# Raw multi-engine kernel for reversed-decay linear attention fused with a lookup-table SiLU feed-forward: LUT weight build, fp16 hi/lo splits, per-group pipeline and its semaphores

A Trainium2 kernel in raw Bass, reviewed for correctness before it was run.

## The reference

~~~python
import numpy as np
import jax
import jax.numpy as jnp
def _softmax(x, axis=-1):
    return jax.nn.softmax(x, axis=axis)
def _gelu(x):
    return jax.nn.gelu(x, approximate=True)
def _silu(x):
    return jax.nn.silu(x)
def _sigmoid(x):
    return jax.nn.sigmoid(x)
def _layernorm(x, axis=-1, eps=1e-05):
    m = jnp.mean(x, axis=axis, keepdims=True)
    v = jnp.var(x, axis=axis, keepdims=True)
    return (x - m) / jnp.sqrt(v + eps)
def _scatter_add(tgt, idx, src, axis=0):
    return tgt.at[idx].add(src)
def _segment_sum(src, seg, n):
    return jax.ops.segment_sum(src, seg, n)
kernel_name = 'mk_recurrent_d1_jaxref_r4_18acc3'
def setup_inputs(seed: int=0):
    np.random.seed(seed)
    _w = jnp.asarray
    def _L0_attn_setup():
        import jax, jax.numpy as jnp
        import numpy as np
        B, T, V, D = (4, 512, 512, 128)
        key = jax.random.key(seed)
        ks = jax.random.split(key, 8)
        x = jax.random.normal(ks[0], (B, T, V), dtype=jnp.float32)
        Wq = 0.02 * jax.random.normal(ks[1], (V, D), dtype=jnp.float32)
        Wk = 0.02 * jax.random.normal(ks[2], (3, V, D), dtype=jnp.float32)
        Wv = 0.02 * jax.random.normal(ks[3], (3, V, D), dtype=jnp.float32)
        Wo = 0.02 * jax.random.normal(ks[4], (D, V), dtype=jnp.float32)
        Wg = 0.02 * jax.random.normal(ks[5], (V, 3), dtype=jnp.float32)
        decay_logits = jnp.array([0.0, 3.0, 5.0], dtype=jnp.float32)
        out_scale = jnp.float32(0.1)
        return {'x': x, 'Wq': Wq, 'Wk': Wk, 'Wv': Wv, 'Wo': Wo, 'Wg': Wg, 'decay_logits': decay_logits, 'out_scale': out_scale}
    _L0_attn_in = _L0_attn_setup()
    def _L0_ffn_setup():
        import jax, jax.numpy as jnp
        import numpy as np
        HIDDEN = 512
        INTER = 1376
        LUT_SIZE = 16
        def _ghost_linear(x, idx, lut):
            w = lut[idx]
            return jnp.einsum('bsh,oh->bso', x, w)
        key = jax.random.key(seed)
        k_x, k_lut, k_g, k_u, k_d = jax.random.split(key, 5)
        x = jax.random.normal(k_x, (2, 1024, HIDDEN), dtype=jnp.float32)
        lut = jax.random.normal(k_lut, (LUT_SIZE,), dtype=jnp.float32) * 0.02
        gate_idx = jax.random.randint(k_g, (INTER, HIDDEN), 0, LUT_SIZE, dtype=jnp.int32)
        up_idx = jax.random.randint(k_u, (INTER, HIDDEN), 0, LUT_SIZE, dtype=jnp.int32)
        down_idx = jax.random.randint(k_d, (HIDDEN, INTER), 0, LUT_SIZE, dtype=jnp.int32)
        return {'x': x, 'lut': lut, 'gate_idx': gate_idx, 'up_idx': up_idx, 'down_idx': down_idx}
    _L0_ffn_in = _L0_ffn_setup()
    _d = {'L0_attn_x': _L0_attn_in['x'], 'L0_attn_Wq': _L0_attn_in['Wq'], 'L0_attn_Wk': _L0_attn_in['Wk'], 'L0_attn_Wv': _L0_attn_in['Wv'], 'L0_attn_Wo': _L0_attn_in['Wo'], 'L0_attn_Wg': _L0_attn_in['Wg'], 'L0_attn_decay_logits': _L0_attn_in['decay_logits'], 'L0_attn_out_scale': _L0_attn_in['out_scale'], 'L0_ffn_lut': _L0_ffn_in['lut'], 'L0_ffn_gate_idx': _L0_ffn_in['gate_idx'], 'L0_ffn_up_idx': _L0_ffn_in['up_idx'], 'L0_ffn_down_idx': _L0_ffn_in['down_idx']}
    _x0 = _d['L0_attn_x']
    _d['L0_attn_x'] = jax.random.normal(jax.random.fold_in(jax.random.key(seed), 1), (8, 1024, 512), dtype=_x0.dtype)
    del _x0
    return _d
def reference(L0_attn_x, L0_attn_Wq, L0_attn_Wk, L0_attn_Wv, L0_attn_Wo, L0_attn_Wg, L0_attn_decay_logits, L0_attn_out_scale, L0_ffn_lut, L0_ffn_gate_idx, L0_ffn_up_idx, L0_ffn_down_idx):
    def _L0_attn_ref(x, Wq, Wk, Wv, Wo, Wg, decay_logits, out_scale):
        import jax, jax.numpy as jnp
        import numpy as np
        B, T, V, D = (4, 512, 512, 128)
        Tn = x.shape[1]
        q = x @ Wq
        gate = jax.nn.softmax(x @ Wg, axis=-1)
        pos = jnp.arange(Tn)
        diff = pos[None, :] - pos[:, None]
        causal = (diff > 0).astype(x.dtype)
        expn = jnp.maximum(diff - 1, 0).astype(x.dtype)
        blended = jnp.zeros(q.shape, dtype=x.dtype)
        for i in range(3):
            k = x @ Wk[i]
            v = x @ Wv[i]
            decay = jax.nn.sigmoid(decay_logits[i])
            w = decay ** expn * causal
            scores = jnp.einsum('btd,bsd->bts', q, k) * w[None]
            retrieved = jnp.einsum('bts,bsd->btd', scores, v)
            blended = blended + gate[..., i:i + 1] * retrieved
        return blended @ Wo * out_scale
    def _L0_ffn_ref(x, lut, gate_idx, up_idx, down_idx):
        import jax, jax.numpy as jnp
        import numpy as np
        HIDDEN = 512
        INTER = 1376
        LUT_SIZE = 16
        def _ghost_linear(x, idx, lut):
            w = lut[idx]
            return jnp.einsum('bsh,oh->bso', x, w)
        gate = _ghost_linear(x, gate_idx, lut)
        up = _ghost_linear(x, up_idx, lut)
        h = jax.nn.silu(gate) * up
        return _ghost_linear(h, down_idx, lut)
    x = L0_attn_x
    xn = _layernorm(x, axis=-1)
    s = _L0_attn_ref(xn, L0_attn_Wq, L0_attn_Wk, L0_attn_Wv, L0_attn_Wo, L0_attn_Wg, L0_attn_decay_logits, L0_attn_out_scale)
    g = _silu(_L0_ffn_ref(xn, L0_ffn_lut, L0_ffn_gate_idx, L0_ffn_up_idx, L0_ffn_down_idx))
    x = x + s * g
    return x
_drawn_inputs = setup_inputs
def setup_inputs(seed=0):
    import zlib
    import numpy as np
    out = dict(_drawn_inputs(seed))
    spreads = {}
    factors = {}
    for name, (base, spread) in spreads.items():
        noise = np.random.default_rng([zlib.crc32(name.encode()), seed]).standard_normal(out[name].shape)
        drawn = base * np.exp(spread * noise) if base else spread * noise
        out[name] = jnp.asarray(drawn.astype(out[name].dtype))
    for name, factor in factors.items():
        out[name] = (out[name] * factor).astype(out[name].dtype)
    return out
~~~

## The kernel

A first version; none has passed the check yet.

The kernel computes `x + s*g` over 8 batches of 1024 tokens. It first expands the index matrices into resident fp16 high and low weight parts, using one-hot matmuls against the 16-entry table. It then runs groups of 512 tokens from the end of each batch towards its start, carrying a decayed key-value state per head, so that the strictly-future attention becomes a chunked recurrence. Attention work and the next group's normalisation and transposes are interleaved with the feed-forward chunks. fp16 hi/lo products with power-of-two scales keep near-fp32 accuracy, and every ordering is written by hand with semaphores.

~~~python
from contextlib import ExitStack
import concourse.bass as bass
from concourse import mybir
ALU = mybir.AluOpType
ACT = mybir.ActivationFunctionType
AX = mybir.AxisListType
F32 = mybir.dt.float32
F16 = mybir.dt.float16
I32 = mybir.dt.int32
RMAX = bass.bass_isa.ReduceOp.max
P = 128
BANK = 512
GT = 4
GRP = GT * P
NLUT = 16
CG = 4
QR = P // CG
XP = 10
WP = 8
HP = -(5 + 2 * WP + XP)
def attention_ffn_kernel(nc, x, idx, lut, wq, wk, wv, wo, wg, decay_logits, out_scale, out):
    NTOK, V = x.shape
    D = wq.shape[1]
    NH = wk.shape[0]
    KC = V // P
    F = 1376
    FC = -(-F // P)
    FM = [min(P, F - m * P) for m in range(FC)]
    T = 1024
    NB = NTOK // T
    GPB = T // GRP
    assert GPB == 2 and KC == 4 and D == P and V == BANK and NH == 3
    NBLK = idx.shape[0]
    W_UP, W_DOWN = KC * F, 2 * KC * F
    UNR = 3
    assert NBLK % UNR == 0 and NBLK * BANK >= W_DOWN + FC * V
    QKV = (1 + 2 * NH) * D + NH
    CK, CV, CGT = D, (1 + NH) * D, (1 + 2 * NH) * D
    HD = NH * D
    with ExitStack() as ctx:
        def sb(name, shape, dt):
            return ctx.enter_context(nc.sbuf_tensor(name, shape, dt))
        def ps(name, dt=F32):
            return ctx.enter_context(nc.psum_tensor(name, [P, BANK], dt))
        def sem(name):
            return ctx.enter_context(nc.semaphore(name))
        w_hi = sb("w_hi", [P, NBLK * BANK], F16)
        w_lo = sb("w_lo", [P, NBLK * BANK], F16)
        a_hi = sb("a_hi", [P, KC, QKV], F16)
        a_lo = sb("a_lo", [P, KC, QKV], F16)
        wo_sb = sb("wo_sb", [P, V], F32)
        x_sb = sb("x_sb", [P, 2, GT, V], F32)
        xhat = sb("xhat", [P, GT, V], F32)
        xt_hi = sb("xt_hi", [P, 2, KC, GRP], F16)
        xt_lo = sb("xt_lo", [P, 2, KC, GRP], F16)
        n_qk, n_v = (1 + NH) * GRP, GT * HD
        attn = sb("attn", [P, n_qk + 2 * n_v], F32)
        qk = attn[:, 0:n_qk].rearrange("p (j t) -> p j t", j=1 + NH)
        v_sb = attn[:, n_qk:n_qk + n_v].rearrange("p (t c) -> p t c", t=GT)
        vb_sb = attn[:, n_qk + n_v:n_qk + 2 * n_v].rearrange("p (t c) -> p t c", t=GT)
        state = sb("state", [P, HD], F32)
        faded = sb("faded", [P, HD], F32)
        mixed = sb("mixed", [P, 2, D], F32)
        ident = sb("ident", [P, P], F32)
        mask = sb("mask", [P, NH, P], F32)
        fade_s = sb("fade_s", [P, NH, P], F32)
        fade_t = sb("fade_t", [P, NH], F32)
        fade_tile = sb("fade_tile", [P, NH, P], F32)
        decay = sb("decay", [P, NH], F32)
        dlog = sb("dlog", [P, NH], F32)
        oscale = sb("oscale", [P, 1], F32)
        nhalf = sb("nhalf", [P, GT], F32)
        amax = sb("amax", [P, 5], F32)
        gmax = sb("gmax", [P, 5], F32)
        ebits = sb("ebits", [P, 5], I32)
        up_e = sb("up_e", [P, 5], I32)
        down_e = sb("down_e", [P, 5], I32)
        hf_e = sb("hf_e", [P, 2], I32)
        scale_up = sb("scale_up", [P, 5], I32)
        scale_down = sb("scale_down", [P, 5], I32)
        scale_hf = sb("scale_hf", [P, 2], I32)
        stats = sb("stats", [P, GT, 6], F32)
        moments = sb("moments", [P, GT, 2], F32)
        var = sb("var", [P, GT], F32)
        rstd = sb("rstd", [P, GT], F32)
        logit = sb("logit", [P, GT, NH], F32)
        lmax = sb("lmax", [P, GT], F32)
        lsub = sb("lsub", [P, GT, NH], F32)
        lth = sb("lth", [P, GT, NH], F32)
        lnum = sb("lnum", [P, GT, NH], F32)
        lden = sb("lden", [P, GT, NH], F32)
        lrec = sb("lrec", [P, GT, NH], F32)
        lexp = sb("lexp", [P, GT, NH], F32)
        lsum = sb("lsum", [P, GT], F32)
        lrs = sb("lrs", [P, GT], F32)
        gate = sb("gate", [P, GT, NH], F32)
        gate_t = sb("gate_t", [P, GT, NH], F32)
        lutrow = sb("lutrow", [P, NLUT], F32)
        lutcol = sb("lutcol", [P, CG], F32)
        lut_sc = sb("lut_sc", [P, CG], F32)
        lut_hi = sb("lut_hi", [P, CG], F16)
        lut_hi32 = sb("lut_hi32", [P, CG], F32)
        lut_lo32 = sb("lut_lo32", [P, CG], F32)
        pidx = sb("pidx", [P, 1], I32)
        pquad = sb("pquad", [P, 1], I32)
        code = sb("code", [P, CG], F32)
        eye4 = sb("eye4", [P, CG, QR], F32)
        eye = sb("eye", [P, QR], F32)
        pick_hi = sb("pick_hi", [P, CG, QR], F16)
        pick_lo = sb("pick_lo", [P, CG, QR], F16)
        HB = FC * GRP * 2
        sizes = dict(h_hi=HB, h_lo=HB, sg=2 * 2048, h32=2 * 2048, g=2 * 2048, y1=2 * 2048, y=GT * 2048,
                     bl=GRP * 4, kn=2 * HD * 4, pr=2 * HD * 4)
        build = UNR * CG * CG * BANK * 2
        region = sb("region", [P, max(sum(sizes.values()), build) // 4], F32)
        at = {}
        pos = 0
        for k, n in sizes.items():
            at[k] = region[:, pos // 4:(pos + n) // 4]
            pos += n
        h_hi = at["h_hi"].bitcast(F16).rearrange("p (m t) -> p m t", m=FC)
        h_lo = at["h_lo"].bitcast(F16).rearrange("p (m t) -> p m t", m=FC)
        sg = at["sg"].rearrange("p (b t) -> p b t", b=2)
        h32 = at["h32"].rearrange("p (b t) -> p b t", b=2)
        g_sb = at["g"].rearrange("p (b t) -> p b t", b=2)
        y1 = at["y1"].rearrange("p (b t) -> p b t", b=2)
        y_sb = at["y"].rearrange("p (b t) -> p b t", b=GT)
        blend_t = at["bl"].rearrange("p (b t) -> p b t", b=GT)
        k_nat = at["kn"].rearrange("p (b t) -> p b t", b=2)
        probs = at["pr"].rearrange("p (b h t) -> p b h t", b=2, h=NH)
        n_oh = UNR * CG * CG * BANK // 2
        onehot = region[:, 0:n_oh].bitcast(F16).rearrange("p (u j q c) -> p u j q c", u=UNR, j=CG, q=CG)
        a32 = attn[:, 0:KC * QKV].rearrange("p (k c) -> p k c", k=KC)
        n_ix = CG * BANK // 2
        spare = x_sb[:, 1].rearrange("p t v -> p (t v)")
        codes = [c.bitcast(F16).rearrange("p (q c) -> p q c", q=CG)
                 for c in (attn[:, KC * QKV:KC * QKV + n_ix], spare[:, 0:n_ix], spare[:, n_ix:2 * n_ix])]
        G = [ps("G0"), ps("G1")]
        U = [ps("U0"), ps("U1")]
        B = [ps("B0"), ps("B1"), ps("B2"), ps("B3")]
        LUHI = [G[0], G[1], B[0]]
        LULO = [U[0], U[1], B[1]]
        s_x = [sem("x_in0"), sem("x_in1")]
        s_y = [sem(f"y_out{t}") for t in range(GT)]
        s_idx = [sem(f"codes_in{u}") for u in range(UNR)]
        s_w = sem("qkv_in")
        s_wo = sem("wo_in")
        s_small = sem("small_in")
        s_const = sem("const_ready")
        s_cstep = sem("const_step")
        s_init = sem("init_step")
        s_amax = sem("amax_ready")
        s_gmax = sem("gmax_ready")
        s_scale = sem("scales_ready")
        s_dec = sem("decay_step")
        s_pow = sem("power_step")
        s_pick = sem("pick_ready")
        s_lhi = sem("lut_step")
        s_ahi = sem("a_hi_ready")
        s_alo = sem("a_lo_ready")
        s_oh = sem("onehot_ready")
        s_lu = sem("lookup_done")
        s_wst = sem("w_stored")
        s_bn = sem("bn_done")
        s_mv = sem("moments_done")
        s_var = sem("var_done")
        s_rstd = sem("rstd_done")
        s_xh = sem("xhat_ready")
        s_xt = sem("xt_in_psum")
        s_xhi = sem("xt_hi_ready")
        s_xlo = sem("xt_lo_ready")
        s_pqk = sem("qk_in_psum")
        s_qk = sem("qk_ready")
        s_pv = sem("v_in_psum")
        s_v = sem("v_ready")
        s_lg = sem("logits_ready")
        s_vb = sem("vb_ready")
        s_sm = sem("softmax_step")
        s_th = sem("tanh_ready")
        s_pkn = sem("k_nat_in_psum")
        s_kn = sem("k_nat_ready")
        s_psc = sem("scores_in_psum")
        s_pr = sem("probs_ready")
        s_pat = sem("retrieved_in_psum")
        s_mix = sem("mix_step")
        s_pu = sem("update_in_psum")
        s_fade = sem("state_faded")
        s_st = sem("state_ready")
        s_pbl = sem("blend_in_psum")
        s_bl = sem("blend_ready")
        s_pg = sem("gate_in_psum")
        s_pup = sem("up_in_psum")
        s_sg = sem("silu_ready")
        s_h = sem("h_ready")
        s_hhi = sem("h_hi_ready")
        s_hlo = sem("h_lo_ready")
        s_pf = sem("ffn_in_psum")
        s_pso = sem("attn_in_psum")
        s_g = sem("g_ready")
        s_y1 = sem("product_ready")
        s_yr = sem("y_ready")
        x_v = x.rearrange("(n t p) v -> n p t v", t=GT, p=P)
        out_v = out.rearrange("(n t p) v -> n p t v", t=GT, p=P)
        f_up = scale_up[:, :].bitcast(F32)
        f_down = scale_down[:, :].bitcast(F32)
        f_hf = scale_hf[:, :].bitcast(F32)
        SCORES = {0: 3, 2: 2, 4: 1, 6: 0}
        RETRIEVE = {1: 3, 3: 2, 5: 1, 7: 0}
        BLEND = {2: 3, 4: 2, 6: 1, 8: 0}
        NEXT_T = {2: 0, 4: 1, 6: 2, 8: 3}
        PARTS = ((0, CK), (CK, CV), (CV, CGT), (CGT, QKV))
        NSM = 10
        NMIX = 2 * NH
        def row_group(i, g):
            return i * GPB + (GPB - 1 - g)
        block = ctx.enter_context(nc.Block())
        @block.sync
        def _(sp):
            sp.dma_start(lutrow[:, :], lut.partition_broadcast(P)).then_inc(s_small, 16)
            for c in range(CG):
                src = lut.rearrange("(j c) -> c j", c=CG)[c]
                sp.dma_start(lutcol[QR * c:QR * (c + 1), :], src.partition_broadcast(QR),
                             allow_slow_non_contiguous=True).then_inc(s_small, 16)
            sp.dma_start(dlog[:, :], decay_logits.partition_broadcast(P)).then_inc(s_small, 16)
            sp.dma_start(oscale[:, :], out_scale.partition_broadcast(P)).then_inc(s_small, 16)
            sp.dma_start(x_sb[:, 0], x_v[row_group(0, 0)]).then_inc(s_x[0], 16)
            sp.dma_start(a32[:, :, 0:D], wq.rearrange("(c p) d -> p c d", p=P)).then_inc(s_w, 16)
            for h in range(NH):
                sp.dma_start(a32[:, :, CK + h * D:CK + (h + 1) * D],
                             wk[h].rearrange("(c p) d -> p c d", p=P)).then_inc(s_w, 16)
                sp.dma_start(a32[:, :, CV + h * D:CV + (h + 1) * D],
                             wv[h].rearrange("(c p) d -> p c d", p=P)).then_inc(s_w, 16)
            sp.dma_start(a32[:, :, CGT:QKV], wg.rearrange("(c p) d -> p c d", p=P)).then_inc(s_w, 16)
            sp.dma_start(wo_sb[:, :], wo).then_inc(s_wo, 16)
            sp.wait_ge(s_oh, CG * NBLK)
            def group(i, g, last):
                gi = i * GPB + g
                if not last:
                    sp.wait_ge(s_yr, gi * GT)
                    nxt = row_group(i + (g + 1) // GPB, (g + 1) % GPB)
                    sp.dma_start(x_sb[:, 1 - g], x_v[nxt]).then_inc(s_x[1 - g], 16)
                for t in range(GT):
                    sp.wait_ge(s_yr, gi * GT + t + 1)
                    sp.dma_start(out_v[row_group(i, g)][:, t], y_sb[:, t]).then_inc(s_y[t], 16)
            with sp.Fori(0, NB - 1) as i:
                for g in range(GPB):
                    group(i, g, False)
            for g in range(GPB):
                group(NB - 1, g, g == GPB - 1)
            for t in range(GT):
                sp.wait_ge(s_y[t], 16 * NB * GPB)
        @block.gpsimd
        def _(pool):
            def load_codes(b):
                u = b % UNR
                if b >= UNR:
                    pool.wait_ge(s_oh, CG * (b - UNR + 1))
                rows = idx[b].rearrange("p q c -> p (q c)").unsqueeze(0).broadcast_to([CG, QR, CG * BANK])
                pool.dma_start(codes[u].rearrange("p q c -> p (q c)"), rows).then_inc(s_idx[u], 16)
            for b in range(UNR):
                load_codes(b)
            nc.gpsimd.iota(pidx[:, :], pattern=[[0, 1]], base=0, channel_multiplier=1).then_inc(s_const, 1)
            nc.gpsimd.memset(eye4[:, :, :], 0.0).then_inc(s_cstep, 1)
            nc.gpsimd.memset(ident[:, :], 0.0).then_inc(s_cstep, 1)
            pool.wait_ge(s_cstep, 2)
            nc.gpsimd.affine_select(out=eye4[:, :, :], in_=eye4[:, :, :], compare_op=ALU.not_equal, fill=1.0, base=0,
                                    pattern=[[-QR, CG], [-1, QR]], channel_multiplier=1).then_inc(s_const, 1)
            nc.gpsimd.affine_select(out=ident[:, :], in_=ident[:, :], compare_op=ALU.not_equal, fill=1.0, base=0,
                                    pattern=[[-1, P]], channel_multiplier=1).then_inc(s_const, 1)
            nc.gpsimd.memset(nhalf[:, :], -0.5).then_inc(s_cstep, 1)
            pool.wait_ge(s_amax, 5)
            nc.gpsimd.partition_all_reduce(gmax[:, 0:5], amax[:, 0:5], P, RMAX).then_inc(s_gmax, 1)
            pool.wait_ge(s_cstep, 3)
            pool.wait_ge(s_var, 2)
            nc.gpsimd.tensor_tensor(rstd[:, :], var[:, :], nhalf[:, :], ALU.pow).then_inc(s_rstd, 1)
            for b in range(UNR, 2 * UNR):
                load_codes(b)
            nc.gpsimd.iota(fade_s[:, :, :], pattern=[[0, NH], [0, P]], base=0, channel_multiplier=1,
                           allow_small_or_imprecise_dtypes=True).then_inc(s_cstep, 1)
            nc.gpsimd.iota(fade_t[:, :], pattern=[[0, NH]], base=P - 1, channel_multiplier=-1,
                           allow_small_or_imprecise_dtypes=True).then_inc(s_cstep, 1)
            nc.gpsimd.memset(fade_tile[:, :, :], float(P)).then_inc(s_cstep, 1)
            nc.gpsimd.iota(mask[:, :, :], pattern=[[0, NH], [-1, P]], base=-1, channel_multiplier=1,
                           allow_small_or_imprecise_dtypes=True).then_inc(s_cstep, 1)
            pool.wait_ge(s_cstep, 7)
            nc.gpsimd.tensor_scalar(mask[:, :, :], mask[:, :, :], 0.0, None, ALU.max).then_inc(s_cstep, 1)
            pool.wait_ge(s_dec, 3)
            pool.wait_ge(s_cstep, 8)
            wide = decay[:, :].unsqueeze(2).broadcast_to([P, NH, P])
            for n, m in enumerate((mask, fade_s, fade_tile)):
                nc.gpsimd.tensor_tensor(m[:, :, :], wide, m[:, :, :], ALU.pow).then_inc(s_pow, 1)
            nc.gpsimd.tensor_tensor(fade_t[:, :], decay[:, :], fade_t[:, :], ALU.pow).then_inc(s_pow, 1)
            pool.wait_ge(s_pow, 4)
            nc.gpsimd.affine_select(out=mask[:, :, :], in_=mask[:, :, :], compare_op=ALU.is_gt, fill=0.0, base=0,
                                    pattern=[[0, NH], [-1, P]], channel_multiplier=1).then_inc(s_pow, 1)
            for b in range(2 * UNR, NBLK):
                load_codes(b)
            pool.wait_ge(s_scale, 3)
            for n, (a, b) in enumerate(PARTS):
                pool.wait_ge(s_ahi, 2 * n + 2)
                nc.gpsimd.tensor_tensor(a_lo[:, :, a:b], a32[:, :, a:b], a_hi[:, :, a:b],
                                        ALU.subtract).then_inc(s_alo, 1)
            def group(i, g):
                gi = i * GPB + g
                pool.wait_ge(s_var, 2 * gi + 4)
                nc.gpsimd.tensor_tensor(rstd[:, :], var[:, :], nhalf[:, :], ALU.pow).then_inc(s_rstd, 1)
            with pool.Fori(0, NB - 1) as i:
                for g in range(GPB):
                    group(i, g)
            group(NB - 1, 0)
        @block.scalar
        def _(act):
            act.wait_ge(s_small, 16 * (CG + 3))
            nc.scalar.activation(decay[:, :], dlog[:, :], ACT.Exp, scale=-1.0).then_inc(s_dec, 1)
            def xt_high(par, t, n):
                act.wait_ge(s_xt, n)
                nc.scalar.activation(xt_hi[:, par, :, t * P:(t + 1) * P],
                                     B[2][:, :].rearrange("p (k c) -> p k c", k=KC), ACT.Copy).then_inc(s_xhi, 1)
            for t in range(GT):
                xt_high(0, t, t + 1)
            def a_high():
                act.wait_ge(s_w, 16 * (2 + 2 * NH))
                act.wait_ge(s_scale, 3)
                for n, (a, b) in enumerate(PARTS):
                    nc.scalar.activation(a32[:, :, a:b], a32[:, :, a:b], ACT.Copy,
                                         scale=f_up[:, n:n + 1]).then_inc(s_ahi, 1)
                    act.wait_ge(s_ahi, 2 * n + 1)
                    nc.scalar.activation(a_hi[:, :, a:b], a32[:, :, a:b], ACT.Copy).then_inc(s_ahi, 1)
            def store(i, u):
                b = i * UNR + u
                col = bass.ds(b * BANK, BANK)
                act.wait_ge(s_lu, b + 1)
                nc.scalar.activation(w_hi[:, col], LUHI[u][:, :], ACT.Copy).then_inc(s_wst, 1)
                nc.scalar.activation(w_lo[:, col], LULO[u][:, :], ACT.Copy).then_inc(s_wst, 1)
            with act.Fori(0, NBLK // UNR) as i:
                for u in range(UNR):
                    store(i, u)
            a_high()
            def group(i, g, last):
                gi = i * GPB + g
                for j in range(1 + NH):
                    act.wait_ge(s_pqk, gi * (1 + NH) + j + 1)
                    n = min(j, 1)
                    nc.scalar.activation(qk[:, j], B[j % 2][:, :], ACT.Copy,
                                         scale=f_down[:, n:n + 1]).then_inc(s_qk, 1)
                for t in range(GT):
                    act.wait_ge(s_pv, gi * GT + t + 1)
                    nc.scalar.activation(v_sb[:, t], B[2 + t % 2][:, 0:HD], ACT.Copy,
                                         scale=f_down[:, 2:3]).then_inc(s_v, 1)
                    nc.scalar.activation(logit[:, t], B[2 + t % 2][:, HD:HD + NH], ACT.Copy,
                                         scale=f_down[:, 3:4]).then_inc(s_lg, 1)
                act.wait_ge(s_sm, gi * NSM + 2)
                nc.scalar.activation(lth[:, :, :], lsub[:, :, :], ACT.Tanh, scale=0.5).then_inc(s_th, 1)
                for m in range(FC):
                    M = FM[m]
                    act.wait_ge(s_pg, gi * FC + m + 1)
                    if m >= 2:
                        act.wait_ge(s_h, gi * FC + m - 1)
                    nc.scalar.activation(sg[0:M, m % 2], G[m % 2][0:M, :], ACT.Silu,
                                         scale=f_down[0:M, 4:5]).then_inc(s_sg, 1)
                    act.wait_ge(s_h, gi * FC + m + 1)
                    nc.scalar.activation(h_hi[0:M, m], h32[0:M, m % 2], ACT.Copy).then_inc(s_hhi, 1)
                    if m in SCORES:
                        n = m // 2
                        act.wait_ge(s_pkn, gi * GT + n + 1)
                        nc.scalar.activation(k_nat[:, n % 2], B[0][:, 0:HD], ACT.Copy).then_inc(s_kn, 1)
                    if m in NEXT_T and not last:
                        xt_high(1 - g, NEXT_T[m], gi * GT + GT + NEXT_T[m] + 1)
                    if m in BLEND:
                        act.wait_ge(s_pbl, gi * GT + m // 2)
                        nc.scalar.activation(blend_t[:, BLEND[m]], B[3][:, 0:P], ACT.Copy).then_inc(s_bl, 1)
                for t in range(GT):
                    act.wait_ge(s_pf, gi * GT + t + 1)
                    if t >= 2:
                        act.wait_ge(s_y1, gi * GT + t - 1)
                    nc.scalar.activation(g_sb[:, t % 2], G[(t + 1) % 2][:, :], ACT.Silu,
                                         scale=f_hf[:, 1:2]).then_inc(s_g, 1)
            with act.Fori(0, NB - 1) as i:
                for g in range(GPB):
                    group(i, g, False)
            for g in range(GPB):
                group(NB - 1, g, g == GPB - 1)
        @block.vector
        def _(dve):
            V_ = nc.vector
            init = [0]
            def step(ins):
                init[0] += 1
                ins.then_inc(s_init, 1)
                dve.wait_ge(s_init, init[0])
            def norm(par, loads, gi, t0=0):
                def aggregate(t):
                    V_.bn_aggr(moments[:, t], stats[:, t]).then_inc(s_mv, 1)
                def variance(a, b):
                    V_.tensor_scalar(var[:, a:b], moments[:, a:b, 1], 1e-5, 2.0 ** (-2 * XP), ALU.add,
                                     ALU.mult).then_inc(s_var, 1)
                n0 = gi * GT
                dve.wait_ge(s_x[par], loads)
                for t in range(GT):
                    if t >= 2:
                        dve.wait_ge(s_bn, n0 + t - 1)
                    V_.bn_stats(stats[:, t], x_sb[:, par, t]).then_inc(s_bn, 1)
                    if t >= 2:
                        aggregate(t - 2)
                dve.wait_ge(s_bn, n0 + GT)
                dve.wait_ge(s_mv, n0 + 2)
                variance(0, 2)
                aggregate(2)
                aggregate(3)
                dve.wait_ge(s_mv, n0 + GT)
                variance(2, 4)
            def xhat_tile(par, gi, t):
                if t == 0:
                    dve.wait_ge(s_rstd, gi + 1)
                V_.tensor_scalar(xhat[:, t], x_sb[:, par, t], moments[:, t, 0:1], rstd[:, t:t + 1],
                                 ALU.subtract, ALU.mult).then_inc(s_xh, 1)
            def xt_low(par, t, n):
                dve.wait_ge(s_xhi, n)
                V_.tensor_tensor(xt_lo[:, par, :, t * P:(t + 1) * P],
                                 B[2][:, :].rearrange("p (k c) -> p k c", k=KC),
                                 xt_hi[:, par, :, t * P:(t + 1) * P], ALU.subtract).then_inc(s_xlo, 1)
            def compare(i, u, first):
                b = i * UNR + u
                dve.wait_ge(s_idx[u], 16 * i + 16)
                if not first:
                    dve.wait_ge(s_lu, b - UNR + 1)
                for j in range(CG):
                    V_.tensor_scalar(onehot[:, u, j], codes[u], code[:, j:j + 1], None,
                                     ALU.is_equal).then_inc(s_oh, 1)
            dve.wait_ge(s_const, 1)
            step(V_.tensor_scalar(pquad[:, :], pidx[:, :], 5, None, ALU.logical_shift_right))
            for j in range(CG):
                ins = V_.tensor_scalar(code[:, j:j + 1], pquad[:, :], float(CG * j), None, ALU.add)
                ins.then_inc(s_init, 1)
                init[0] += 1
            dve.wait_ge(s_init, init[0])
            dve.wait_ge(s_small, 16 * (CG + 3))
            V_.tensor_reduce(amax[:, 4:5], lutrow[:, :], AX.X, ALU.max, apply_absolute_value=True).then_inc(s_amax, 1)
            dve.wait_ge(s_w, 16 * (2 + 2 * NH))
            for n, (a, b) in enumerate(PARTS):
                V_.tensor_reduce(amax[:, n:n + 1], a32[:, :, a:b], AX.XY, ALU.max,
                                 apply_absolute_value=True).then_inc(s_amax, 1)
            dve.wait_ge(s_dec, 1)
            V_.tensor_scalar(decay[:, :], decay[:, :], 1.0, None, ALU.add).then_inc(s_dec, 1)
            dve.wait_ge(s_dec, 2)
            V_.reciprocal(decay[:, :], decay[:, :]).then_inc(s_dec, 1)
            norm(0, 16, 0)
            for u in range(UNR):
                compare(0, u, True)
            dve.wait_ge(s_gmax, 1)
            step(V_.tensor_scalar(ebits[:, :], gmax[:, :].bitcast(I32), 23, None, ALU.logical_shift_right))
            step(V_.tensor_scalar(ebits[:, 0:4], ebits[:, 0:4], 40.0, 200.0, ALU.max, ALU.min))
            step(V_.tensor_scalar(ebits[:, 4:5], ebits[:, 4:5], 90.0, 165.0, ALU.max, ALU.min))
            step(V_.tensor_scalar(up_e[:, :], ebits[:, :], -1.0, 254.0 + WP, ALU.mult, ALU.add))
            step(V_.tensor_scalar(down_e[:, :], ebits[:, :], float(-WP - XP), None, ALU.add))
            step(V_.tensor_scalar(hf_e[:, 0:1], ebits[:, 4:5], -1.0, 254.0 + WP + HP, ALU.mult, ALU.add))
            step(V_.tensor_scalar(hf_e[:, 1:2], ebits[:, 4:5], 3.0, 127.0 - 3 * 127 - 3 * WP - XP - HP,
                                  ALU.mult, ALU.add))
            V_.tensor_scalar(scale_up[:, :], up_e[:, :], 23, None, ALU.logical_shift_left).then_inc(s_scale, 1)
            V_.tensor_scalar(scale_down[:, :], down_e[:, :], 23, None, ALU.logical_shift_left).then_inc(s_scale, 1)
            V_.tensor_scalar(scale_hf[:, :], hf_e[:, :], 23, None, ALU.logical_shift_left).then_inc(s_scale, 1)
            dve.wait_ge(s_scale, 3)
            step(V_.tensor_scalar(lut_sc[:, :], lutcol[:, :], f_up[:, 4:5], None, ALU.mult))
            step(V_.tensor_copy(lut_hi[:, :], lut_sc[:, :]))
            step(V_.tensor_copy(lut_hi32[:, :], lut_hi[:, :]))
            step(V_.tensor_tensor(lut_lo32[:, :], lut_sc[:, :], lut_hi32[:, :], ALU.subtract))
            dve.wait_ge(s_const, 3)
            step(V_.tensor_reduce(eye[:, :], eye4[:, :, :].rearrange("p a c -> p c a"), AX.X, ALU.add))
            for j in range(CG):
                V_.tensor_scalar(pick_hi[:, j], eye[:, :], lut_hi32[:, j:j + 1], None, ALU.mult).then_inc(s_pick, 1)
                V_.tensor_scalar(pick_lo[:, j], eye[:, :], lut_lo32[:, j:j + 1], None, ALU.mult).then_inc(s_pick, 1)
            for t in range(GT):
                xhat_tile(0, 0, t)
            for t in range(GT):
                xt_low(0, t, t + 1)
            with dve.Fori(1, NBLK // UNR) as i:
                for u in range(UNR):
                    compare(i, u, False)
            def softmax(gi):
                n0 = gi * NSM
                wide = lambda ap: ap[:, :].unsqueeze(2).broadcast_to([P, GT, NH])
                dve.wait_ge(s_lg, gi * GT + GT)
                V_.tensor_reduce(lmax[:, :], logit[:, :, :], AX.X, ALU.max).then_inc(s_sm, 1)
                dve.wait_ge(s_sm, n0 + 1)
                V_.tensor_tensor(lsub[:, :, :], logit[:, :, :], wide(lmax), ALU.subtract).then_inc(s_sm, 1)
                dve.wait_ge(s_th, gi + 1)
                V_.tensor_scalar(lnum[:, :, :], lth[:, :, :], 1.0, None, ALU.add).then_inc(s_sm, 1)
                V_.tensor_scalar(lden[:, :, :], lth[:, :, :], -1.0, 1.0, ALU.mult, ALU.add).then_inc(s_sm, 1)
                dve.wait_ge(s_sm, n0 + 4)
                V_.reciprocal(lrec[:, :, :], lden[:, :, :]).then_inc(s_sm, 1)
                dve.wait_ge(s_sm, n0 + 5)
                V_.tensor_tensor(lexp[:, :, :], lnum[:, :, :], lrec[:, :, :], ALU.mult).then_inc(s_sm, 1)
                dve.wait_ge(s_sm, n0 + 6)
                V_.tensor_reduce(lsum[:, :], lexp[:, :, :], AX.X, ALU.add).then_inc(s_sm, 1)
                dve.wait_ge(s_sm, n0 + 7)
                V_.reciprocal(lrs[:, :], lsum[:, :]).then_inc(s_sm, 1)
                dve.wait_ge(s_sm, n0 + 8)
                V_.tensor_tensor(gate[:, :, :], lexp[:, :, :], wide(lrs), ALU.mult).then_inc(s_sm, 1)
                dve.wait_ge(s_sm, n0 + 9)
                V_.tensor_tensor(gate_t[:, :, :], gate[:, :, :],
                                 fade_t[:, :].unsqueeze(1).broadcast_to([P, GT, NH]), ALU.mult).then_inc(s_sm, 1)
            def mix(gi, g, n, t):
                c0 = (gi * GT + n) * NMIX
                dve.wait_ge(s_pat, gi * GT + n + 1)
                if n == 0:
                    dve.wait_ge(s_sm, gi * NSM + NSM)
                acc = mixed[:, n % 2]
                V_.tensor_scalar(acc, B[3][:, 0:D], gate[:, t, 0:1], None, ALU.mult).then_inc(s_mix, 1)
                for h in range(1, NH):
                    dve.wait_ge(s_mix, c0 + h)
                    V_.scalar_tensor_tensor(out=acc, in0=B[3][:, h * D:(h + 1) * D], scalar=gate[:, t, h:h + 1],
                                            in1=acc, op0=ALU.mult, op1=ALU.add).then_inc(s_mix, 1)
                for h in range(NH):
                    dve.wait_ge(s_mix, c0 + NH + h)
                    V_.scalar_tensor_tensor(out=acc, in0=B[2][:, h * D:(h + 1) * D], scalar=gate_t[:, t, h:h + 1],
                                            in1=acc, op0=ALU.mult, op1=ALU.add).then_inc(s_mix, 1)
            def update_state(i, g, n):
                if n == GT - 1 and g == GPB - 1:
                    dve.wait_ge(s_pat, (i * GPB + g) * GT + n + 1)
                    V_.memset(state[:, :], 0.0).then_inc(s_st, 1)
                    return
                k = i * (GPB * GT - 1) + g * GT + n
                dve.wait_ge(s_st, i * GPB * GT + g * GT + n + 1)
                V_.tensor_tensor(faded[:, :], state[:, :], fade_tile[:, :, :].rearrange("p h c -> p (h c)"),
                                 ALU.mult).then_inc(s_fade, 1)
                dve.wait_ge(s_fade, k + 1)
                dve.wait_ge(s_pu, k + 1)
                V_.tensor_tensor(state[:, :], B[0][:, 0:HD], faded[:, :], ALU.add).then_inc(s_st, 1)
            def group(i, g, last):
                gi = i * GPB + g
                for t in range(GT):
                    dve.wait_ge(s_v, gi * GT + t + 1)
                    V_.tensor_tensor(vb_sb[:, t], v_sb[:, t], fade_s[:, :, :].rearrange("p h c -> p (h c)"),
                                     ALU.mult).then_inc(s_vb, 1)
                softmax(gi)
                if not last:
                    norm(1 - g, 16 * (i + g) + 16, gi + 1)
                    for t in range(GT):
                        xhat_tile(1 - g, gi + 1, t)
                def low(m):
                    M = FM[m]
                    dve.wait_ge(s_hhi, gi * FC + m + 1)
                    V_.tensor_tensor(h_lo[0:M, m], h32[0:M, m % 2], h_hi[0:M, m], ALU.subtract).then_inc(s_hlo, 1)
                for m in range(FC):
                    M = FM[m]
                    dve.wait_ge(s_sg, gi * FC + m + 1)
                    dve.wait_ge(s_pup, gi * FC + m + 1)
                    if m >= 2:
                        dve.wait_ge(s_hlo, gi * FC + m - 1)
                    V_.scalar_tensor_tensor(out=h32[0:M, m % 2], in0=sg[0:M, m % 2], scalar=f_hf[0:M, 0:1],
                                            in1=U[m % 2][0:M, :], op0=ALU.mult, op1=ALU.mult).then_inc(s_h, 1)
                    if m:
                        low(m - 1)
                    if m in SCORES:
                        n = m // 2
                        dve.wait_ge(s_psc, gi * GT + n + 1)
                        V_.tensor_tensor(probs[:, n % 2].rearrange("p h c -> p (h c)"), B[1][:, 0:HD],
                                         mask[:, :, :].rearrange("p h c -> p (h c)"), ALU.mult).then_inc(s_pr, 1)
                    if m in NEXT_T and not last:
                        xt_low(1 - g, NEXT_T[m], gi * GT + GT + NEXT_T[m] + 1)
                    if m in RETRIEVE:
                        mix(gi, g, m // 2, RETRIEVE[m])
                        update_state(i, g, m // 2)
                low(FC - 1)
                for t in range(GT):
                    dve.wait_ge(s_g, gi * GT + t + 1)
                    dve.wait_ge(s_pso, gi * GT + t + 1)
                    dve.wait_ge(s_yr, gi * GT + max(t - 1, 0))
                    V_.scalar_tensor_tensor(out=y1[:, t % 2], in0=U[(t + 1) % 2][:, :], scalar=oscale[:, 0:1],
                                            in1=g_sb[:, t % 2], op0=ALU.mult, op1=ALU.mult).then_inc(s_y1, 1)
                    dve.wait_ge(s_y1, gi * GT + t + 1)
                    dve.wait_ge(s_y[t], gi * 16)
                    V_.tensor_tensor(y_sb[:, t], y1[:, t % 2], x_sb[:, g, t], ALU.add).then_inc(s_yr, 1)
            dve.wait_ge(s_pow, 5)
            V_.memset(state[:, :], 0.0).then_inc(s_st, 1)
            with dve.Fori(0, NB - 1) as i:
                for g in range(GPB):
                    group(i, g, False)
            for g in range(GPB):
                group(NB - 1, g, g == GPB - 1)
        @block.tensor
        def _(pe):
            T_ = nc.tensor
            def x_transposes(t, n):
                pe.wait_ge(s_xh, n)
                for k in range(KC):
                    ins = T_.transpose(B[2][:, k * P:(k + 1) * P], xhat[:, t, k * P:(k + 1) * P], ident[:, :])
                ins.then_inc(s_xt, 1)
            pe.wait_ge(s_const, 3)
            for t in range(GT):
                if t:
                    pe.wait_ge(s_xlo, t)
                x_transposes(t, t + 1)
            def look_up(i, u, first):
                b = i * UNR + u
                if not first:
                    pe.wait_ge(s_wst, 2 * (b - UNR + 1))
                for j in range(CG):
                    pe.wait_ge(s_oh, b * CG + j + 1)
                    for pick, bank in ((pick_hi, LUHI[u]), (pick_lo, LULO[u])):
                        for q in range(CG):
                            ins = T_.matmul(bank[QR * q:QR * (q + 1), :], pick[:, j], onehot[:, u, j, q],
                                            start=(j == 0), stop=(j == CG - 1))
                ins.then_inc(s_lu, 1)
            pe.wait_ge(s_pick, 2 * CG)
            for u in range(UNR):
                look_up(0, u, True)
            with pe.Fori(1, NBLK // UNR) as i:
                for u in range(UNR):
                    look_up(i, u, False)
            def three(bank, pairs, cols, M=P):
                n = 0
                for k, (sh, sl, mh, ml) in enumerate(pairs):
                    for a, b in ((sh, mh), (sh, ml), (sl, mh)):
                        ins = T_.matmul(bank[0:M, 0:cols], a, b, start=(n == 0), stop=(n == 3 * len(pairs) - 1))
                        n += 1
                return ins
            def scores(gi, g, n, t):
                cols = slice(t * P, (t + 1) * P)
                if n == 0:
                    pe.wait_ge(s_qk, gi * (1 + NH) + 1 + NH)
                else:
                    pe.wait_ge(s_st, gi * GT + n + 1)
                for h in range(NH):
                    ins = T_.transpose(B[0][:, h * D:(h + 1) * D], qk[:, 1 + h, cols], ident[:, :])
                ins.then_inc(s_pkn, 1)
                if n:
                    pe.wait_ge(s_pr, gi * GT + n)
                for h in range(NH):
                    ins = T_.matmul(B[1][:, h * D:(h + 1) * D], qk[:, 1 + h, cols], qk[:, 0, cols],
                                    start=True, stop=True)
                ins.then_inc(s_psc, 1)
            def retrieve(i, g, n, t):
                gi = i * GPB + g
                cols = slice(t * P, (t + 1) * P)
                pe.wait_ge(s_st, gi * GT + n + 1)
                T_.matmul(B[2][:, 0:HD], qk[:, 0, cols], state[:, :], start=True, stop=True)
                pe.wait_ge(s_pr, gi * GT + n + 1)
                if n == 0:
                    pe.wait_ge(s_v, gi * GT + GT)
                for h in range(NH):
                    ins = T_.matmul(B[3][:, h * D:(h + 1) * D], probs[:, n % 2, h], v_sb[:, t, h * D:(h + 1) * D],
                                    start=True, stop=True)
                ins.then_inc(s_pat, 1)
                if n == GT - 1 and g == GPB - 1:
                    return
                pe.wait_ge(s_kn, gi * GT + n + 1)
                if n == 0:
                    pe.wait_ge(s_vb, gi * GT + GT)
                for h in range(NH):
                    ins = T_.matmul(B[0][:, h * D:(h + 1) * D], k_nat[:, n % 2, h * D:(h + 1) * D],
                                    vb_sb[:, t, h * D:(h + 1) * D], start=True, stop=True)
                ins.then_inc(s_pu, 1)
            def blend(gi, n):
                pe.wait_ge(s_mix, (gi * GT + n + 1) * NMIX)
                T_.transpose(B[3][:, 0:P], mixed[:, n % 2], ident[:, :]).then_inc(s_pbl, 1)
            def group(i, g, last):
                gi = i * GPB + g
                xh, xl = xt_hi[:, g], xt_lo[:, g]
                pe.wait_ge(s_xlo, gi * GT + GT)
                for j in range(1 + NH):
                    if j >= 2:
                        pe.wait_ge(s_qk, gi * (1 + NH) + j - 1)
                    elif j == 0:
                        pe.wait_ge(s_st, gi * GT + 1)
                    three(B[j % 2], [(a_hi[:, k, j * D:(j + 1) * D], a_lo[:, k, j * D:(j + 1) * D],
                                      xh[:, k], xl[:, k]) for k in range(KC)], GRP).then_inc(s_pqk, 1)
                for t in range(GT):
                    cols = slice(t * P, (t + 1) * P)
                    if t >= 2:
                        pe.wait_ge(s_lg, gi * GT + t - 1)
                    elif t == 1:
                        pe.wait_ge(s_bl, gi * GT)
                    three(B[2 + t % 2], [(xh[:, k, cols], xl[:, k, cols], a_hi[:, k, CV:QKV], a_lo[:, k, CV:QKV])
                                         for k in range(KC)], HD + NH).then_inc(s_pv, 1)
                for m in range(FC):
                    M = FM[m]
                    if m >= 2:
                        pe.wait_ge(s_sg, gi * FC + m - 1)
                    else:
                        pe.wait_ge(s_g, gi * GT)
                    for off, bank, done in ((0, G[m % 2], s_pg), (W_UP, U[m % 2], s_pup)):
                        if off:
                            if m >= 2:
                                pe.wait_ge(s_h, gi * FC + m - 1)
                            else:
                                pe.wait_ge(s_y1, gi * GT)
                        w = [off + k * F + m * P for k in range(KC)]
                        three(bank, [(w_hi[:, c:c + M], w_lo[:, c:c + M], xh[:, k], xl[:, k])
                                     for k, c in enumerate(w)], GRP, M).then_inc(done, 1)
                    if m in SCORES:
                        scores(gi, g, m // 2, SCORES[m])
                    if m in BLEND:
                        blend(gi, m // 2 - 1)
                    if m in NEXT_T and not last:
                        pe.wait_ge(s_mix, (gi * GT + m // 2) * NMIX)
                        x_transposes(NEXT_T[m], gi * GT + GT + NEXT_T[m] + 1)
                    if m in RETRIEVE:
                        if m > 1:
                            if not last:
                                pe.wait_ge(s_xlo, gi * GT + GT + m // 2)
                            pe.wait_ge(s_bl, gi * GT + m // 2)
                        else:
                            pe.wait_ge(s_lg, gi * GT + GT)
                        retrieve(i, g, m // 2, RETRIEVE[m])
                for t in range(GT):
                    cols = slice(t * P, (t + 1) * P)
                    bf, bs = G[(t + 1) % 2], U[(t + 1) % 2]
                    if t >= 2:
                        pe.wait_ge(s_g, gi * GT + t - 1)
                    else:
                        pe.wait_ge(s_h, gi * FC + FC - 1 + t)
                    for k in range(FC):
                        K = FM[k]
                        if t == 0:
                            pe.wait_ge(s_hlo, gi * FC + k + 1)
                        c = W_DOWN + k * V
                        hh, hl = h_hi[0:K, k, cols], h_lo[0:K, k, cols]
                        wh, wl = w_hi[0:K, c:c + V], w_lo[0:K, c:c + V]
                        for n, (a, b) in enumerate(((hh, wh), (hh, wl), (hl, wh))):
                            ins = T_.matmul(bf[:, :], a, b, start=(k == 0 and n == 0), stop=(k == FC - 1 and n == 2))
                    ins.then_inc(s_pf, 1)
                    if t >= 2:
                        pe.wait_ge(s_y1, gi * GT + t - 1)
                    if t == 0:
                        pe.wait_ge(s_bl, gi * GT + GT)
                    T_.matmul(bs[:, :], blend_t[:, t], wo_sb[:, :], start=True, stop=True).then_inc(s_pso, 1)
            pe.wait_ge(s_wst, 2 * NBLK)
            pe.wait_ge(s_alo, 4)
            pe.wait_ge(s_wo, 16)
            with pe.Fori(0, NB - 1) as i:
                for g in range(GPB):
                    group(i, g, False)
            for g in range(GPB):
                group(NB - 1, g, g == GPB - 1)
def kernel(**inputs):
    import numpy as np
    import concourse.bacc as bacc
    from concourse.bass_utils import run_bass_kernel_spmd as run
    a = {k.replace("L0_", ""): np.ascontiguousarray(v) for k, v in inputs.items()}
    B, T, V = a["attn_x"].shape
    F = a["ffn_gate_idx"].shape[0]
    chunks = -(-F // 128)
    down = np.zeros((chunks * 128, V), a["ffn_down_idx"].dtype)
    down[:F] = a["ffn_down_idx"].T
    parts = [w.T.reshape(V // 128, 128, F).transpose(1, 0, 2).reshape(128, -1)
             for w in (a["ffn_gate_idx"], a["ffn_up_idx"])]
    parts.append(down.reshape(chunks, 128, V).transpose(1, 0, 2).reshape(128, -1))
    cols = sum(p.shape[1] for p in parts)
    blocks = -(-cols // 512)
    blocks += -blocks % 3
    idx = np.zeros((128, blocks * 512), down.dtype)
    idx[:, :cols] = np.concatenate(parts, 1)
    idx = idx.reshape(4, 32, blocks, 512).transpose(2, 1, 0, 3)
    arrays = {
        "x": a["attn_x"].reshape(B * T, V), "idx": idx, "lut": a["ffn_lut"],
        "wq": a["attn_Wq"], "wk": a["attn_Wk"], "wv": a["attn_Wv"], "wo": a["attn_Wo"], "wg": a["attn_Wg"],
        "decay_logits": a["attn_decay_logits"], "out_scale": a["attn_out_scale"].reshape(1),
    }
    arrays = {k: np.ascontiguousarray(v) for k, v in arrays.items()}
    nc = bacc.Bacc("TRN2", target_bir_lowering=False, num_devices=1)
    args = [nc.dram_tensor(f"in_{k}", v.shape, mybir.dt.from_np(v.dtype), kind="ExternalInput").ap()
            for k, v in arrays.items()]
    out = nc.dram_tensor("out_y", (B * T, V), F32, kind="ExternalOutput").ap()
    attention_ffn_kernel(nc, *args, out)
    r = run(nc, [{f"in_{k}": v for k, v in arrays.items()}], core_ids=[0])
    return r.results[0]["out_y"].reshape(B, T, V)
~~~

## The check

The check is the build for the chip, then a run in the instruction-level simulator with its race detector on. The run must end, and the outputs must be finite and agree with the reference within bounds. The ways it can end:

A. it passes
B. a data race: two accesses to the same memory (SBUF, PSUM or DRAM) that nothing orders, a PSUM bank conflict among them
C. a semaphore race: a wait that different increments can meet, or an increment or clear that is not ordered with a wait and can change what the wait sees
D. deadlock or hang: instructions wait on each other for ever, whether the build finds the cycle, the simulator stops, or the run times out
E. NaN or inf turns up in an output or on the way
F. wrong values: finite, but they differ from the reference by more than the check allows
G. a read of memory that was never written or still holds another tile's data, or an access out of bounds
H. the build refuses the kernel: no space, an operand or instruction that the hardware rules do not allow, or a check of the builder such as low-precision accumulation
I. the chip stops the program with an error

## The review, before the run

**Space (highest risk).** Per partition, the `sb` tensors add up as follows.
- `w_hi` and `w_lo` take 67,584 B, `region` 55,296 and `attn` 20,480.
- `x_sb` and the two `xt` tensors take 16,384 each; the rest is small.
- The raw total is 212,132 B. Rounding each tensor up to 32 B gives about 212,770.
- The Trainium skill's SBUF page leaves about 208 KiB (212,992 B) after the descriptor scratch. It fits, but only just, and coarser padding would not fit.

PSUM is exactly eight banks.

**Aliases.**
- `codes[1]` and `codes[2]` lie in `x_sb[:, 1]`. The first DMA there follows `sp.wait_ge(s_oh, CG * NBLK)`.
- `a32` lies under `qk` and `v_sb`. PE waits `s_alo` 4 before any group, and ACT overwrites only after `s_pqk`.
- `onehot` lies under the main-phase buffers. Their writers all follow PE work issued after the lookups.

**Build phase.**
- 16,640 columns make 33 blocks, divisible by 3.
- `compare` waits `s_lu >= b-2`, `look_up` waits `s_wst >= 2(b-2)`, and `load_codes` waits `s_oh >= 4(b-2)`. Each frees exactly the slot being reused.
- Four accumulation groups are open in one bank but in different 32-partition quadrants. The PSUM page allows this, since a start clears only the quadrants it writes.
- Pool reaches `load_codes(3)` only after `s_var` 2, which DVE supplies without needing those codes. There is no cycle.

**PSUM banks in a group.**
- B0 carries q/k, then the key transpose, then the state update. These are ordered by `s_qk`, `s_kn` and `s_st`.
- The odd case is n=3, g=1, where `retrieve` returns before waiting on `s_kn`. ACT's read of B0 at m=6 precedes its fourth `s_bl` at m=8. PE waits on that with `pe.wait_ge(s_bl, gi * GT + GT)` before the next group writes B0. Closed.
- B1 is released by `s_pr`.
- B2 alternates between retrieval and transposes. `s_mix` releases it to the transposes and `s_xlo` releases it back. In the last group, blend's `s_mix` wait serves.
- B3 is released by `s_bl`.
- The tail uses G/U[(t+1)%2]. `s_h >= gi*11+10+t` covers chunks 9 and 10.

**Counts.**
- `s_st` is 1 + 4 per group.
- `s_pu` and `s_fade` are 7 per batch, matching `k = i * (GPB * GT - 1) + ...`.
- `s_mix` is 24 per group and `s_sm` is 10.
- `s_rstd` is 1 + 15.
- `s_x` waits are `16*(i+g)+16` for both parities, each with one load in flight. `s_y[t]` also has one DMA in flight.
- Shared DMA semaphores (`s_small` 7, `s_w` 8) are waited on only at their totals.

**Same-engine dependencies.** Read-after-write on DVE, ACT and Pool is waited on: `step`, `s_bn`/`s_mv`, `s_mix`, `s_y1`, and `s_ahi` 2n+1. `low` sees `h32` through `s_hhi`. `mixed`, `probs` and `k_nat` are double-buffered, and their old PE readers precede the awaited PE increment.

**Maths.**
- The mask exponent is s−t−1 with s>t.
- The cross-tile weight is `fade_t` (127−t) times state weight `fade_s` (s).
- The state fades by decay^128 and is cleared after g=1.
- Scale exponents cancel: 135−e, +10, e−145. For the down product, 384−3e meets 3e−384.
- With e near 122, `h32` carries 2^5, far from fp16 overflow. xhat·1024 stays near 5,000.
- The tanh softmax has denominator at least 1.

**Uninitialised reads.** None found. The 96-row last chunk uses `0:M` and `0:K` throughout.

**Operands.** No DVE operation takes two PSUM tensors or mixes start quadrants. The int32-to-fp16 DMA is issued from Pool, as a cast requires. Four forms cannot be closed from the text:
- the `[4,32,2048]` source against a `[128,2048]` destination;
- an M=32 output starting at partition 96;
- `tensor_tensor` with `pow` on Pool;
- the SBUF margin.

The place that deserves the least trust is the SBUF total, together with these build-time forms. The synchronisation closes.

A 0.60, B 0.08, C 0.03, D 0.04, E 0.02, F 0.05, G 0.02, H 0.15, I 0.01

Forecast: A.

## The result

The version passed the check.

## Why

No earlier version and no run with a part left out is shown. The explanation rests on the code and on this one pass. Every slip named below is not run.

**Space.** The `sb` tensors add up to 212,132 B per partition, against the about 208 KiB the review allows. The build accepted them. The aliasing makes this possible: `onehot`, 49,152 B, lies in the 55,296 B `region`, and `a32` and `codes[0]` lie in `attn`. A separate `onehot` tensor would exceed the limit.

**Aliases.** `x_sb[:, 1]` holds two code buffers until SP passes `sp.wait_ge(s_oh, CG * NBLK)`, which is 132, the count after the last compare. A wait four lower would let the x load overwrite codes that a compare may still read. `qk`, `v_sb` and the first 12 columns of `vb_sb` lie over `a32`. They are written only after the first `s_pqk`, and PE sends that only after `pe.wait_ge(s_alo, 4)`, which follows the last read of `a32`.

**Lookup.** There are 33 blocks and three slots. PE reuses a bank pair after `pe.wait_ge(s_wst, 2 * (b - UNR + 1))`, which means both stores of block b-3 are done. Waiting for one fewer could let the low bank be overwritten before ACT copies it. Each bank holds four open accumulations at `bank[QR * q:QR * (q + 1), :]`, one per 32-partition quadrant. A start in one therefore does not clear the written-bits of another.

**B0.** The bank serves q/k, the transposed keys and the state update. Seven of a batch's eight tiles do a state update. After n=3, g=1, `retrieve` returns before its `s_kn` wait, and `update_state` raises `s_st` without reading B0. The usual `s_kn` wait therefore does not cover ACT's copy of B0 at m=6. Other PE waits cover it. At m=7 PE passes `pe.wait_ge(s_bl, gi * GT + m // 2)`, which needs the group's third `s_bl`, and ACT raises that at m=6 after the copy. The tail's `pe.wait_ge(s_bl, gi * GT + GT)` needs the fourth, raised at m=8, so it covers the copy again.

**B2 and B3.** Retrieval from the state shares B2 with the next group's transposes. `pe.wait_ge(s_mix, (gi * GT + m // 2) * NMIX)` hands the bank to the transposes, and `s_xlo` hands it back. The last group has no transposes, and the `s_mix` wait in `blend` takes their place. `s_bl` frees B3.

**Counts.** `s_st` is 1 before the loop and rises by 4 per group, so `gi * GT + n + 1` names the state before tile n. `s_fade` and `s_pu` rise by 7 per batch, as `k = i * (GPB * GT - 1) + g * GT + n` assumes. Had `k` used 8 per batch, DVE would wait from the second batch for increments that never come.

**Direction.** Groups run from the end of a batch, since `row_group` returns `i * GPB + (GPB - 1 - g)`, and tiles run 3 to 0. A tile sees only later tokens. The weight across neighbouring tiles is decay to the power (127 - t) + s, which equals 128 + s - t - 1. `memset` clears the state after g=1.

**Numbers.** The weight scale 2^(135-e) and xhat's 2^10 are undone by 2^(e-145). In the down path, 2^(384-3e) meets 2^(3e-384). With e near 122, `h32` carries 2^5. The softmax denominator `1 - tanh` is at least 1, because `lsub` is never positive.

The evidence does not settle the size of the output error or of the SBUF margin after the builder's rounding. Nor does the run show which of the waits are redundant.

## On a chip

The pass leaves open the chip's own activation results for `ACT.Silu`, `ACT.Tanh` and `ACT.Exp`: the Trainium skill's "ScalarE: Activation LUTs" page says these functions come from piecewise-cubic tables built to per-function error budgets, and nothing shown compares them with the simulator. Speed on a chip is also not run.

## The review in hindsight

The forecast was right. The deciding step was to give every PSUM bank a release and then look for the trip where the usual release is missing. The review found it at "The odd case is n=3, g=1, where `retrieve` returns before waiting on `s_kn`", and closed it with the tail's `s_bl` wait and ACT's program order. That argument holds, but the `s_bl` wait at m=7 already closes the case by the same program order, so the tail's wait is not the one that B0 depends on.

It also summed SBUF tensor by tensor instead of assuming that the layout fits. Its raw total, 212,132 B, agrees with the declarations. One phrase is loose: "`x_sb` and the two `xt` tensors take 16,384 each" is true only if the two `xt` tensors are counted together, at 8,192 B apiece. The total does count them that way.

Four points were left open, and H got 0.15 for them: the broadcast DMA shape, the M=32 output at partition 96, `pow` on Pool and the SBUF margin. The pass settles that build and simulator accept all four. Naming them as unresolved was fair, since the printed code alone does not decide them.

The review's "Maths" part checks exponents and overflow but gives no size for the fp16 low parts or for the dropped low-by-low product. The verdict did not turn on that.

## What to carry to other kernels

When one PSUM bank serves several producers in turn, write down the release for each hand-over, then look for the trip with an early return or a skipped branch and find which later wait covers it. When a semaphore does not rise on every trip, derive its wait index from the real count per outer iteration, as `k` does here with 7 per batch. When buffers are laid over one another to fit SBUF, add up the bytes and name the last reader of the old contents and the wait that follows it.
